# A change to a kernel

A Trainium2 kernel in raw Bass. Each change is traced through the code before it is run; then its result is given, and at the end why.

## The inputs

From the reference program:

~~~python
kernel_name = 'mk_vit_tower_d1_tok_img768_r4_dde462'
~~~

The reference program's inputs, by name, type and shape:

~~~text
x: float32 [2, 3, 64, 64]
L0_tok_ln_gamma: float32 [144]
L0_tok_ln_beta: float32 [144]
L0_tok_W: float32 [144, 192]
L0_tok_b: float32 [192]
L0_attn_W_attn: float32 [192, 576]
L0_attn_b_attn: float32 [576]
L0_attn_W_proj: float32 [192, 192]
L0_attn_b_proj: float32 [192]
L0_ffn_router_w: float32 [192, 4]
L0_ffn_router_b: float32 [4]
L0_ffn_w1: float32 [4, 192, 192]
L0_ffn_b1: float32 [4, 192]
L0_ffn_w2: float32 [4, 192, 192]
L0_ffn_b2: float32 [4, 192]
~~~

## The kernel

This version passes the check below. Parts that the changes do not touch are left out, as marked.

~~~python
import concourse.bass as bass
from concourse import mybir
from contextlib import ExitStack
def vit_tower(nc, x, tok_gamma, tok_beta, tok_w, tok_b, w_attn, b_attn, w_proj, b_proj,
              router_w, router_b, w1, b1, w2, b2, out):
    fp32 = mybir.dt.float32
    fp32r = mybir.dt.float32r
    bf16 = mybir.dt.bfloat16
    ALU = mybir.AluOpType
    ACT = mybir.ActivationFunctionType
    AX = mybir.AxisListType
    P = 128
    B, C, IMG, _ = x.shape
    PATCH = 4
    SHIFT = PATCH // 2
    G = IMG // PATCH
# ... lines 17 to 21 left out
    D = tok_w.shape[1]
    DB = D - P
    S = G * G
    TPB = S // P
    NT = B * TPB
    TOK = B * S
# ... lines 28 to 34 left out
    NE, HID = router_w.shape[1], w1.shape[2]
    NH = NE * HID
# ... lines 37 to 43 left out
    PREFILL = {("max_t", 0): 2, ("x2_t", 2): 2, ("qkv", 2): 2, ("qkv", 3): 1, ("pv", 2): 3, ("max_t", 4): 1, ("max_t", 5): 5,
               ("x3_t", 0): 2, ("x3_t", 1): 2}
    OFF = float(2 ** 30)
    ctx = ExitStack()
    with ctx:
        def sb(name, shape, dt=fp32):
            return ctx.enter_context(nc.sbuf_tensor(name, shape, dt))
        def sem(name):
            return ctx.enter_context(nc.semaphore(name))
# ... lines 53 to 56 left out
        tokens = sb("tokens", [P, NT, F])
# ... lines 58 to 63 left out
        gb_planes = sb("gb_planes", [2, F])
        gb = sb("gb", [P, 2, 2])
        minus_mean = sb("minus_mean", [P, P])
        ones = sb("ones", [P, P])
# ... lines 68 to 81 stand in the diff
        b2_both = sb("b2_both", [P, D], fp32r)
        ident = sb("ident", [P, P])
        ident_r = sb("ident_r", [P, P], fp32r)
        ident_b = sb("ident_b", [P, P], bf16)
        later = sb("later", [P, P], bf16)
        expert_rows = sb("expert_rows", [NE, NH])
# ... lines 88 to 90 left out
        first_wins = sb("first_wins", [P, TPB, NE])
        stats = sb("stats", [P, NT, 6])
        mv = sb("mv", [P, NT, 2])
        var_eps = sb("var_eps", [P, NT])
        rstd = sb("rstd", [P, NT])
# ... lines 96 to 101 stand in the diff
        qk_t = sb("qk_t", [P, NG, 4, TOK], fp32r)
        v_aug = sb("v_aug", [P, NT, H, 2, HS])
        neg_max = sb("neg_max", [P, 2, TPB, HG])
        max_parts = sb("max_parts", [P, 2, TPB, 2, 2, SLOT], fp32r)
        probs = sb("probs", [P, 2, HG * (S + P)])
        QB = S // 32
        ctx_q = sb("ctx_q", [P, 2, QB, 2, HS])
# ... lines 109 to 114 stand in the diff
        onehot_t = sb("onehot_t", [P, TOK], fp32r)
        hidden = sb("hidden", [P, B, HC, S])
        skip = sb("skip", [P, NT, D])
        result = sb("result", [P, NT, D])
        big = [ctx.enter_context(nc.psum_tensor(f"big{i}", [P, 3 * 512], fp32)) for i in range(2)]
        small = [ctx.enter_context(nc.psum_tensor(f"small{i}", [P, 512], fp32)) for i in range(2)]
        def order(text):
            return [(stage, int(n)) for stage, n in (use.split() for use in text.split(","))]
        ORDER = order(
            "centre 0, tok_t 0, const 0, tok 0, tok_t 1, tok_t 2, tok 1, tok 2, x2_t 0, x2_t 1, qkv 0, qkv 1,"
            "turn 0, turn 1, scores 0, scores 1, max_t 0, v 0, expo 0, x2_t 2, max_t 1, qkv 2, scores 2,"
            "qkv 3, pv 0, turn 2, expo 1, max_t 2, v 1, turn 3, pv 1, expo 2, scores 3, pv 2, scores 4,"
            "max_t 3, proj 0, expo 3, max_t 4, scores 5, expo 4, max_t 5, x3_t 0, expo 5, pv 3, route 0, pv 4,"
            "hidden 0, onehot_t 0, pv 5, more 0, more 1, proj 1, mask 0, mask 1, mask 2, y 0, x3_t 1, y 1,"
            "route 1, hidden 1, more 2, onehot_t 1, more 3, mask 3, mask 4, mask 5, y 2, y 3")
# ... lines 130 to 136 stand in the diff
            "t_stats 0, centre 0, t_var 0, t_stats 1, t_stats 2, t_var 1, h 0, h_stats 0, h_var 0, h 1,"
            "h_stats 1, h_norm 0, h_var 1, t_stats 3, t_var 2, h_norm 1, h 2, h 3, low_q 0, low_k 0, bias 0,"
# ... lines 139 to 145 stand in the diff
            "clear 0, root 0, slots 0, root 1, root 2, root 3, root 4, root 5, clear 2, causal 0, clear 1,"
            "causal 1, causal 2, root 6, skip 0, causal 3, causal 4, causal 5, root 7, skip 1")
        BIG_STAGES = ("qkv", "turn", "scores", "expo", "hidden")
        BIG = [use for use in ORDER if use[0] in BIG_STAGES and use != ("qkv", NT - 1)]
        SMALL_STAGES = ("tok_t", "tok", "x2_t", "v", "max_t", "pv", "proj", "x3_t", "route", "onehot_t", "y")
        SECOND = order(
            "tok_t 1, x2_t 2, qkv 3, v 0, v 1, x3_t 0, route 0, onehot_t 0, y 1, y 3, proj 0, y 0")
        PAIR = (("tok_t", TPB), ("tok", TPB))
        SMALL = [[use for use in ORDER if (use[0] in SMALL_STAGES and use not in PAIR or use == ("qkv", NT - 1))
# ... lines 155 to 157 left out
        ROOTS = [use for use in DVE_ORDER if use[0] in ("t_var", "h_var", "o_var")]
# ... lines 159 to 169 left out
        tokens_in = [sem(f"tokens_in{t}") for t in range(NT)]
        tokw_in, qkvw_in, projw_in, rw_in = sem("tokw_in"), sem("qkvw_in"), sem("projw_in"), sem("rw_in")
# ... lines 172 to 198 left out
        hidden_full = sem("hidden_full")
        v_done = sem("v_done")
        qkvw_zero, xn_tail, xf_done = sem("qkvw_zero"), sem("xn_tail"), sem("xf_done")
        weights_hi, weights_lo = sem("weights_hi"), sem("weights_lo")
# ... lines 203 to 209 stand in the diff
        onehot_zero = sem("onehot_zero")
        hidden_done = sem("hidden_done")
        skip_done = sem("skip_done")
        result_done = sem("result_done")
# ... lines 214 to 216 left out
        h_in, h_out, logit_in, max_done = sem("h_in"), sem("h_out"), sem("logit_in"), sem("max_done")
        warm_set, recip_done, proj_zero = sem("warm_set"), sem("recip_done"), sem("proj_zero")
        block = ctx.enter_context(nc.Block())
        def tok_area(t):
            if t < TPB:
                return small[small_use(("tok", t))[0]][:, 0:D]
            return big[0][:, 1024 + D * (t - TPB):1024 + D * (t - TPB) + D]
        def q_area(t):
            if t == NT - 1:
                return small[small_use(("qkv", t))[0]][:, 0:D]
            return big[big_use(("qkv", t))[0]][:, 0:D]
        def k_area(t):
            if t == NT - 1:
                return small[small_use(("qkv", t))[0]][:, D:2 * D]
            return big[big_use(("qkv", t))[0]][:, 512:512 + D]
        def x3_area(b):
            w, _ = small_use(("x3_t", b))
            return small[w][:, :].rearrange("p (t n) -> p t n", t=TPB)
        def xn_count(stage, n):
            if stage == "o_norm":
                return NT + TPB * (n + 1)
            return NORMS.index((stage, n)) + 1
        def stats_count(stage, n):
            if stage == "o_stats":
                return 2 * NT + n + 1
# ... lines 242 to 244 left out
        def q_ready(t):
            if t == NT - 1:
# ... lines 247 to 249 left out
        def k_ready(t):
            if t == NT - 1:
# ... lines 252 to 254 left out
        def cols(t):
            return slice(P * t, P * t + P)
# ... lines 257 to 260 left out
        def load_chunks(queue, dst, rows, done, blocks=1):
            for c, p0, r0, r1 in ((0, 0, 0, P), (1, 0, P, D), (1, DB, P, D)):
                d = dst[p0:p0 + r1 - r0, c, :]
                if blocks > 1:
                    d = d.rearrange("d (e n) -> d e n", e=blocks)
                queue.dma_start(d, rows(slice(r0, r1))).then_inc(done, 16)
        @block.sync
        def _(sp):
            x_rows = x.rearrange("b c (i r) w -> b i c (r w)", r=PATCH)
            for b in range(B):
                sp.dma_start(img[b:B * G:B, :, :].rearrange("i (c r) w -> i c (r w)", c=C),
                             x_rows[b]).then_inc(img_in, 16)
            sp.dma_start(first_up[:, :, SHIFT:PATCH, :], x[:, :, 0:SHIFT, :]).then_inc(first_in, 16)
            planes = tok_w.rearrange("(q c) n -> c q n", c=F // 16)
            sp.dma_start(tokw[:, 0, :], planes[0:P // 16]).then_inc(tokw_in, 16)
            sp.wait_ge(tokw_zero, 1)
            sp.dma_start(tokw[P - FB:, 1, :], planes[P // 16:]).then_inc(tokw_in, 16)
            sp.wait_ge(tokw_zero, 2)
            sp.dma_start(tok_bias[0:1, :], tok_b.rearrange("(a n) -> a n", a=1)).then_inc(bias_row_in, 16)
            sp.wait_ge(patches_done, 4)
            for t in (0, 2, 3):
                regroup(sp, t)
            sp.dma_start(qkvw[:, 0, :], w_attn[0:P]).then_inc(qkvw_in, 16)
            sp.dma_start(qkvw[0:DB, 1, :], w_attn[P:D]).then_inc(qkvw_in, 16)
            sp.wait_ge(qkvw_zero, 1)
            sp.dma_start(qkvw[DB:DB + 1, 1, :], b_attn.rearrange("(a n) -> a n", a=1)).then_inc(qkvw_in, 16)
# ... lines 287 to 293 stand in the diff
            sp.wait_ge(proj_zero, 1)
            heads = w_proj.rearrange("(g j d) n -> j d g n", g=NG, j=HG)
            for j in range(HG):
                p0 = 2 * HS * j
# ... lines 298 to 309 stand in the diff
                sp.wait_ge(result_done, t + 1)
                sp.dma_start(out[t // TPB, cols(t % TPB), :], result[:, t, :]).then_inc(out_done, 16)
            sp.wait_ge(out_done, 16 * NT)
        @block.gpsimd
        def _(pool):
            step = [0]
            def link(ins):
                step[0] += 1
                ins.then_inc(pool_step, 1)
                pool.wait_ge(pool_step, step[0])
            for n, vec in enumerate((tok_gamma, tok_beta)):
                pool.dma_start(gb_rows[n:n + 1, :], vec.rearrange("(a n) -> a n", a=1)).then_inc(gb_in, 16)
            link(nc.gpsimd.memset(ident[:], 0.0))
            link(nc.gpsimd.affine_select(out=ident[:], in_=ident[:], compare_op=ALU.not_equal, fill=1.0,
                                         base=0, pattern=[[-1, P]], channel_multiplier=1))
            nc.gpsimd.tensor_copy(ident_b[:], ident[:]).then_inc(idents, 1)
            link(nc.gpsimd.memset(minus_half[:], -0.5))
            link(nc.gpsimd.memset(new_rows[:], 1.0))
            link(nc.gpsimd.affine_select(out=new_rows[:], in_=new_rows[:], compare_op=ALU.is_ge, fill=0.0,
                                         base=FB - P, pattern=[[0, 1]], channel_multiplier=1))
            link(nc.gpsimd.memset(later[:], 0.0))
            nc.gpsimd.affine_select(out=later[:], in_=later[:], compare_op=ALU.is_ge, fill=MASKED,
                                    base=0, pattern=[[-1, P]], channel_multiplier=1).then_inc(consts, 1)
            for e in range(NE):
                link(nc.gpsimd.memset(first_wins[:, :, e:e + 1], float(NE - e)))
# ... lines 335 to 343 stand in the diff
                elif n == 2:
                    link(nc.gpsimd.memset(expert_rows[:], 0.0))
                    ev = expert_rows[:].rearrange("e (f n) -> e f n", f=NE)
                    nc.gpsimd.affine_select(out=ev, in_=ev, compare_op=ALU.not_equal, fill=OFF, base=0,
                                            pattern=[[-1, NE], [0, HID]], channel_multiplier=1).then_inc(expert_set, 1)
# ... lines 349 to 351 left out
            def root(n):
                stage, t = ROOTS[n]
                if stage == "o_var":
                    t0, t1 = TPB * t, TPB * t + TPB
                else:
                    t0, t1 = t, (t + 1 if t < TPB else NT)
# ... lines 358 to 360 left out
            def causal(u):
                pool.wait_ge(exp_done, u + 1)
                on = probs[:, u % 2, 0:HG * S].rearrange("p (g q) -> p g q", g=HG)[:, :, 0:P]
                off = probs[:, u % 2, HG * S:].rearrange("p (g q) -> p g q", g=HG)
# ... lines 365 to 368 left out
            def skips(b):
                pool.wait_ge(xn_done, xn_count("o_norm", b))
                s = slice(TPB * b, TPB * b + TPB)
                nc.gpsimd.tensor_tensor(skip[:, s, :], h[:, s, :], xn[:, s, 0:D], ALU.add)\
# ... lines 373 to 390 left out
        def _(act):
            for b in range(B):
                rows = x[b, :, SHIFT:IMG - SHIFT, :].rearrange("c (i r) w -> i c (r w)", r=PATCH)
                act.dma_start(img_up[B + b:B * G:B, :, :].rearrange("i (c r) w -> i c (r w)", c=C),
                              rows).then_inc(up_in, 16)
# ... lines 396 to 401 left out
            nc.scalar.activation(gb[:], small[w][:, 0:4].rearrange("p (c v) -> p c v", c=2), ACT.Copy)\
# ... lines 403 to 405 left out
            for c in range(2):
                nc.scalar.activation(tokw_scaled[:, c, :], tokw[:, c, :], ACT.Copy, scale=gb[:, c, 0:1])\
                    .then_inc(w_scaled, 1)
            def rows_cleared(n):
                if n == 0:
                    zeros = warm[:, 0:NH // 2].unsqueeze(1).to_broadcast([P, 2, NH // 2])
                    nc.scalar.activation(w1_lo[0:DB, 1, :].rearrange("p (a n) -> p a n", a=2), zeros[0:DB],
                                         ACT.Copy).then_inc(rows_zero, 1)
                elif n == 1:
                    nc.scalar.activation(onehot_t[:], warm[:, 0:TOK], ACT.Copy).then_inc(ffn_rows_zero, 1)
                else:
                    nc.scalar.activation(b2_both[:], warm[:, 0:D], ACT.Copy).then_inc(ffn_rows_zero, 1)
            def small_in(what):
                w, n = small_use(what)
                act.wait_ge(small_full[w], n + 1)
                return w
            def tok_turned(t):
                if t < TPB:
                    w = small_in(("tok_t", t))
                    nc.scalar.activation(ft[:, :, cols(t)], small[w][:, 0:2 * P].rearrange("p (c q) -> p c q", c=2),
                                         ACT.Copy).then_inc(ft_done, 1)
                else:
                    act.wait_ge(pair_turned, 1)
                    nc.scalar.activation(ft[:, :, S:2 * S].rearrange("p c (t q) -> p c t q", t=TPB),
                                         big[1][:, 0:512].rearrange("p (t c q) -> p c t q", t=TPB, c=2),
                                         ACT.Copy).then_inc(ft_done, 1)
            def x_high(b):
                small_in(("x3_t", b))
                c = slice(S * b, S * b + S)
                nc.scalar.activation(xt[:, 0:2, c].rearrange("p c (t q) -> p c t q", t=TPB),
                                     x3_area(b).rearrange("p t (c q) -> p c t q", c=2), ACT.Copy)\
                    .then_inc(xhi_done, TPB)
            def x_again(n, t0, t1):
                act.wait_ge(xhi_done, n)
                c = slice(P * t0, P * t1)
                nc.scalar.activation(xt[DB:, 3, c], xt[DB:, 1, c].bitcast(fp32), ACT.Copy)\
                    .then_inc(xagain_done, t1 - t0)
            def high_q(t):
                act.wait_ge(*q_ready(t))
                if t >= 2:
                    a2, n2 = big_use(("turn", t - 2))
                    act.wait_ge(big_full[a2], n2 + 1)
                q = q_area(t).rearrange("p (n d) -> p n d", n=H)
                nc.scalar.activation(halves[:, t % 2, 0:H, 1:3, :], q.unsqueeze(2).to_broadcast([P, H, 2, HS]),
                                     ACT.Copy).then_inc(hi_done, 1)
            def high_k(t):
                act.wait_ge(*k_ready(t))
                k = k_area(t).rearrange("p (n d) -> p n d", n=H)
                nc.scalar.activation(halves[:, t % 2, H:2 * H, 1:4:2, :],
                                     k.unsqueeze(2).to_broadcast([P, H, 2, HS]), ACT.Copy).then_inc(hi_done, 1)
            def values_in(b):
                w = small_in(("v", b))
                v = small[w][:, 0:TPB * D].rearrange("p (t n d) -> p t n d", t=TPB, n=H)
                nc.scalar.activation(v_aug[:, TPB * b:TPB * b + TPB, :, 0, :], v, ACT.Copy).then_inc(v_done, 1)
            def turned_halves(t):
                a, m = big_use(("turn", t))
                for g in (0, 2):
# ... lines 463 to 466 left out
                    nc.scalar.activation(qk_t[:, g, :, cols(t)],
                                         big[a][:, 512 * g:512 * g + 512].rearrange("p (n q) -> p n q", n=4),
                                         ACT.Copy).then_inc(turned[g], 1)
            def max_rows(u):
                w = small_in(("max_t", u))
                b, g = u // NG, u % NG
                for r0 in (0, SLOT):
                    nc.scalar.activation(qk_t[r0:r0 + 2, g, 0:2, S * b:S * b + S],
                                         small[w][r0:r0 + 2, :].rearrange("p (n q) -> p n q", n=2),
                                         ACT.Copy).then_inc(maxt_done, 1)
# ... lines 477 to 483 left out
            def gelu(n):
# ... lines 485 to 487 left out
                nc.scalar.activation(hidden[:, b, c:c + 2, :],
                                     big[a][:, S * c:S * (c + 2)].rearrange("p (c q) -> p c q", c=2),
                                     ACT.Gelu).then_inc(hidden_done, 1)
            for stage, n in ACT_ORDER:
                if stage == "tok_t":
                    tok_turned(n)
# ... lines 494 to 502 stand in the diff
                if stage == "x2_t":
                    w = small_in(("x2_t", n))
                    if n < TPB:
                        nc.scalar.activation(xf[:, :, cols(n)], small[w][:, 0:2 * P].rearrange("p (c q) -> p c q", c=2),
                                             ACT.Copy).then_inc(xf_done, 1)
                    else:
                        nc.scalar.activation(xf[:, :, S:2 * S].rearrange("p c (t q) -> p c t q", t=TPB),
                                             small[w][:, :].rearrange("p (t c q) -> p c t q", t=TPB, c=2),
                                             ACT.Copy).then_inc(xf_done, TPB)
                if stage == "const":
                    act.wait_ge(const_full, 1)
                    nc.scalar.activation(tok_const[:], big[0][:, 512:512 + D], ACT.Copy).then_inc(const_done, 1)
                if stage == "zeros":
                    rows_cleared(n)
                if stage == "high_q":
                    high_q(n)
                if stage == "high_k":
                    high_k(n)
                if stage == "v":
                    values_in(n)
                if stage == "turn":
                    turned_halves(n)
                if stage == "max_t":
                    max_rows(n)
                if stage == "exp":
                    exps(n)
                if stage == "x3_t":
# ... lines 530 to 535 left out
        def _(dve):
            step = [0]
            def link(ins):
                step[0] += 1
                ins.then_inc(dve_step, 1)
                dve.wait_ge(dve_step, step[0])
            def small_in(what):
                w, n = small_use(what)
                dve.wait_ge(small_full[w], n + 1)
                return w
# ... lines 546 to 551 left out
            nc.vector.memset(qkvw[DB:, 1, :], 0.0).then_inc(qkvw_zero, 1)
# ... lines 553 to 578 left out
            def variances(stage, n, eps):
                if stage == "o_var":
                    t0, t1 = TPB * n, TPB * n + TPB
                    dve.wait_ge(stats_done, stats_count("o_stats", t1 - 1))
                else:
                    t0, t1 = n, (n + 1 if n < TPB else NT)
# ... lines 585 to 589 left out
                nc.vector.tensor_scalar(var_eps[:, t0:t1], mv[:, t0:t1, 1], eps, None,
                                        ALU.add).then_inc(var_done, 1)
            def normalise(src, t, width):
                nc.vector.tensor_scalar(xn[:, t, 0:width], src, mv[:, t, 0:1], rstd[:, t:t + 1],
                                        ALU.subtract, ALU.mult).then_inc(xn_done, 1)
            def low_halves(lo, w, hi, c):
                rows = slice(0 if c == 0 else DB, P)
                return nc.vector.tensor_tensor(lo[rows, c, :], w[rows, c, :], hi[rows, c, :].bitcast(fp32),
                                               ALU.subtract)
            def x_low(b):
                dve.wait_ge(xhi_done, TPB * (b + 1))
                c = slice(S * b, S * b + S)
                for rows, src, k, hi in ((slice(0, P), slice(0, P), 2, 0), (slice(0, DB), slice(DB, P), 1, 1)):
                    nc.vector.tensor_tensor(
                        xt[rows, k, c].rearrange("p (t q) -> p t q", t=TPB),
                        x3_area(b)[src, :, P * hi:P * hi + P],
                        xt[src, hi, c].bitcast(fp32).rearrange("p (t q) -> p t q", t=TPB),
                        ALU.subtract).then_inc(xlo_done, 1)
            def low_q(t):
                dve.wait_ge(hi_done, 2 * t + (2 if t == NT - 1 else 1))
                q = q_area(t).rearrange("p (n d) -> p n d", n=H)
                nc.vector.tensor_tensor(halves[:, t % 2, 0:H, 3, :], q, halves[:, t % 2, 0:H, 1, :].bitcast(fp32),
                                        ALU.subtract).then_inc(lo_done, 1)
            def low_k(t):
                dve.wait_ge(hi_done, 2 * t + 2)
                k = k_area(t).rearrange("p (n d) -> p n d", n=H)
                nc.vector.tensor_tensor(halves[:, t % 2, H:2 * H, 2, :], k,
                                        halves[:, t % 2, H:2 * H, 1, :].bitcast(fp32),
                                        ALU.subtract).then_inc(lo_done, 1)
            def turned_halves(t):
                a, _ = big_use(("turn", t))
                dve.wait_ge(turn_full, 2 * t + 2)
                nc.vector.tensor_copy(qk_t[:, 1, :, cols(t)],
# ... lines 623 to 635 left out
            def parts(u):
                if u >= 2:
                    w, n = small_use(("max_t", u - 2))
# ... lines 639 to 643 left out
                link(nc.vector.tensor_copy(high, whole))
                nc.vector.tensor_tensor(low, whole, high.bitcast(fp32), ALU.subtract).then_inc(max_split, 1)
            def context(u):
                w = small_in(("pv", u))
                p, pair, half = u % 2, u % NG // 2, u % NG % 2
                nc.vector.transpose(ctx_q[:, p, :, :, :].rearrange("p n o d -> p (n o d)"), small[w][:, 0:S])\
# ... lines 650 to 653 left out
                nc.vector.tensor_tensor(ctx_n[:, pair, :, half, :], ctx_q[:, p, :, 0, :],
                                        recip[:, p, :].unsqueeze(2).to_broadcast([P, QB, HS]),
# ... lines 656 to 661 left out
            def attention_out(b):
                w = small_in(("proj", b))
                dve.wait_ge(h_in, TPB * (b + 1))
                s = slice(TPB * b, TPB * b + TPB)
                nc.vector.tensor_tensor(h[:, s, :], small[w][:, 0:TPB * D].rearrange("p (t d) -> p t d", t=TPB),
                                        h[:, s, :], ALU.add).then_inc(h_out, 1)
                dve.wait_ge(h_out, b + 1)
                for t in range(TPB * b, TPB * b + TPB):
                    nc.vector.bn_stats(stats[:, t, :], h[:, t, :]).then_inc(stats_done, 1)
# ... lines 671 to 681 stand in the diff
                nc.vector.tensor_tensor(onehot[:, s, :, 0:NE], tie[:, s, :].unsqueeze(2).to_broadcast([P, TPB, 2, NE]),
                                        best[:, s].unsqueeze(2).unsqueeze(3).to_broadcast([P, TPB, 2, NE]), ALU.is_equal)\
                    .then_inc(onehot_done, 1)
            def onehot_rows(b):
                w = small_in(("onehot_t", b))
                s = slice(S * b, S * b + S)
                nc.vector.tensor_scalar(xt[0:NE, 3, s], small[w][0:NE, 0:S], 1.0, None,
                                        ALU.subtract).then_inc(onehott_done, 1)
                nc.vector.tensor_copy(onehot_t[0:32 + NE, s], small[w][0:32 + NE, 0:S]).then_inc(onehott_done, 1)
            def last_sum(t):
                w = small_in(("y", t))
                dve.wait_ge(skip_done, t // TPB + 1)
                nc.vector.tensor_tensor(result[:, t, :], small[w][:, 0:D], skip[:, t, :],
                                        ALU.add).then_inc(result_done, 1)
# ... lines 696 to 705 stand in the diff
                                        ALU.subtract).then_inc(bias_split, 1)
                nc.vector.memset(xt[0:DB, 3, :].bitcast(fp32), 1.0).then_inc(ones_set, 1)
            for stage, n in DVE_ORDER:
                if stage == "centre":
# ... lines 710 to 712 left out
                    nc.vector.tensor_tensor(tokw_centred[:, 0, :], big[0][:, 0:D], tokw_scaled[:, 0, :],
                                            ALU.add).then_inc(w_centred, 1)
                    nc.vector.scalar_tensor_tensor(tokw_centred[:, 1, :], big[0][:, 0:D], new_rows[:, 0:1],
                                                   tokw_scaled[:, 1, :], ALU.mult, ALU.add).then_inc(w_centred, 1)
# ... lines 717 to 723 left out
                if stage == "h":
                    if n < TPB:
                        small_in(("tok", n))
# ... lines 727 to 730 left out
                    nc.vector.scalar_tensor_tensor(h[:, n, :], tok_area(n), rstd[:, n:n + 1], tok_const[:],
                                                   ALU.mult, ALU.add).then_inc(h_in, 1)
# ... lines 733 to 744 left out
                if stage == "turn":
                    turned_halves(n)
                if stage == "wide":
                    wide_maxima(n)
                if stage == "narrow":
                    narrow_maxima(n)
                if stage == "parts":
                    if n == 0:
                        dve.wait_ge(consts, 2)
                    parts(n)
                if stage == "ctx":
                    context(n)
                if stage == "o_sum":
                    attention_out(n)
                if stage == "o_var":
                    variances(stage, n, EPS)
                if stage == "o_norm":
                    dve.wait_ge(rstd_done, root_count("o_var", n))
                    for t in range(TPB * n, TPB * n + TPB):
                        normalise(h[:, t, :], t, D)
# ... lines 765 to 779 stand in the diff
                if stage == "onehot_t":
                    onehot_rows(n)
                if stage == "y":
                    last_sum(n)
        @block.tensor
        def _(pe):
            def read_by(what):
                stage, n = what
                return {
                    "tok_t": (ft_done, n + 1), "tok": (h_in, n + 1),
                    "x2_t": (xf_done, n + 1 if n < TPB else NT),
                    "qkv": (lo_done, 2 * n + 2), "turn": (turned[0], n + 1),
                    "scores": (max_done, 2 * n + 2), "max_t": (maxt_done, 2 * n + 2),
                    "expo": (exp_done, n + 1), "pv": (pv_read, n + 1),
                    "proj": (h_out, n + 1),
                    "x3_t": (xlo_done, 2 * (n + 1)), "route": (logit_in, n + 1),
                    "onehot_t": (onehott_done, 2 * n + 2), "hidden": (hidden_done, HC // 2 * (n + 1)),
                    "y": (result_done, n + 1), "v": (v_done, n + 1),
                }[stage]
            def ready(what):
                w, n = small_use(what)
                if n:
                    pe.wait_ge(*read_by(SMALL[w][n - 1]))
                return w
            def big_ready(what):
                a, n = big_use(what)
                if n:
                    last = BIG[2 * (n - 1) + a]
                    pe.wait_ge(*read_by(last))
                    if last[0] == "turn":
# ... lines 810 to 812 left out
            def mm(o, l, r, start=True, stop=True, **k):
                return nc.tensor.matmul(o, l, r, start=start, stop=stop, **k)
# ... lines 815 to 821 left out
            def products(c0, c1, w_hi, w_lo):
                return [(k, w[:, c, c0:c1]) for k, c, w in
                        ((0, 0, w_hi), (0, 0, w_lo), (2, 0, w_hi), (1, 1, w_hi), (3, 1, w_lo))]
            def rows_out(t):
                for c in range(2):
                    last = mm(tok_area(t), ft[:, c, cols(t)], tokw_centred[:, c, :], start=(c == 0), stop=(c == 1))
                return last
            def qkv(t, o, c0, c1):
                for c in range(2):
                    last = mm(o, xf[:, c, cols(t)], qkvw[:, c, c0:c1], start=(c == 0), stop=(c == 1))
                return last
            def turn_halves(t):
                a = big_ready(("turn", t))
# ... lines 835 to 846 left out
            def qk(hd, which, b, c0, c1):
                r = SLOT * (hd % 2)
                return qk_t[r:r + SLOT, hd // HG, 2 * which + hd % HG // 2, S * b + c0:S * b + c1]
            def scores(u):
# ... lines 851 to 857 left out
                areas = [(big[a][:, 0:512].rearrange("p (g k) -> p g k", g=2), S, P),
                         (big[a][:, 512:1024].rearrange("p (g k) -> p g k", g=2), S, P),
                         (big[a][:, 1024:1536].rearrange("p (g k) -> p g k", g=HG), P, 0)]
                for area, width, q0 in areas:
                    if held and held[0] == "scores" and width == P:
                        pe.wait_ge(max_done, 2 * held[1] + 2)
                    mm(area[:, :, width - P:width], ident_b[:],
                       later[:].unsqueeze(1).to_broadcast([P, 512 // width, P]), skip_group_check=True)
                pe.wait_ge(turned[g], TPB * (b + 1))
                for n, odd, j in ((2, 1, 0), (0, 0, 0), (2, 1, 1), (0, 0, 1), (1, 1, 0), (1, 1, 1), (2, 0, 0), (2, 0, 1)):
# ... lines 868 to 871 left out
                    last = mm(area[:, (2 * odd if n == 2 else 0) + j, :], qk(hd, 0, b, q0, q0 + P),
# ... lines 873 to 878 left out
            def max_rows(u):
                w = ready(("max_t", u))
                pe.wait_ge(max_split, u + 1)
                for i in range(TPB):
                    for n in range(2):
                        c = S * n + P * i
                        last = nc.tensor.transpose(
                            small[w][0:SLOT + 2, c:c + P].bitcast(fp32r),
                            max_parts[:, u % 2, i, n, :, :].rearrange("p o s -> p (o s)")[:, 0:SLOT + 2], ident_r[:])
                last.then_inc(small_full[w], 1)
            def shifted_scores(u):
# ... lines 890 to 892 left out
                def place(j, k0):
                    c = (512 * (j % 2) + S * (j // 2)) if k0 == 0 else 1024 + P * (2 * (j % 2) + j // 2)
                    return big[a][:, c:c + S - k0]
                for k0, j in ((P, 0), (P, 2), (0, 1), (0, 0), (0, 3), (0, 2), (P, 1), (P, 3)):
# ... lines 897 to 901 left out
                    last = mm(place(j, k0), qk(hd, 1, b, k0, k0 + P), qk(hd, 0, b, k0, S),
# ... lines 903 to 906 left out
            def values(u):
# ... lines 908 to 911 left out
                for k in range(TPB):
                    pe.wait_ge(causal_done, 2 * u + k + 1)
                    for j in range(HG):
                        n = 2 * (j % 2) + j // 2
                        c = S * n if k == 0 else HG * S + P * n
                        last = mm(small[w][32 * j:32 * j + 32, P * k:S],
                                  v_aug[:, TPB * b + k, HG * g + j, :, :].rearrange("p s d -> p (s d)"),
                                  probs[:, u % 2, c:c + S - P * k], start=(k == 0), stop=(k == 1), skip_group_check=True)
                last.then_inc(small_full[w], 1)
            def project(b):
                w = ready(("proj", b))
                pe.wait_ge(pv_out, 2 * (b + 1))
                for t in range(TPB):
                    for pair in range(2):
                        last = mm(small[w][:, D * t:D * t + D], ctx_t[:, b, pair, cols(t)], projw[:, pair, :],
                                  start=(pair == 0), stop=(pair == 1))
                last.then_inc(small_full[w], 1)
            def hidden_in(b, chunks):
                a, _ = big_use(("hidden", b))
                s = slice(S * b, S * b + S)
                for c in chunks:
                    o = big[a][:, S * c:S * c + S]
                    for n, (k, w) in enumerate(products(P * c, P * c + P, w1_hi, w1_lo)[0:4]):
                        mm(o, w, xt[:, k, s], start=(c % 2 == 0 and n == 0), skip_group_check=True)
            def mask_experts(n):
# ... lines 937 to 939 left out
                s = slice(S * b, S * b + S)
                for c in (c0, c0 + 1):
                    k, w = products(P * c, P * c + P, w1_hi, w1_lo)[4]
                    last = mm(big[a][:, S * c:S * c + S], w, xt[:, k, s], start=False, skip_group_check=True)
                last.then_inc(hidden_full, 1)
            def experts_out(t):
# ... lines 946 to 948 left out
                mm(small[w][:, 0:D], onehot_t[:, cols(t)], b2_both[:], stop=False)
                for c in range(HC):
                    if c % 2 == 0:
                        pe.wait_ge(hidden_done, (HC * b + c) // 2 + 1)
                    last = mm(small[w][:, 0:D], hidden[:, b, c, cols(t % TPB)], w2_sb[:, c, :],
                              start=False, stop=(c == HC - 1))
                last.then_inc(small_full[w], 1)
            def keep_warm(n):
                for i in range(n):
                    mm(big[1][:, 1024:1536], warm[:, 0:P], warm[:])
# ... lines 959 to 963 left out
            nc.tensor.transpose(small[w][:, 0:2], gb_planes[:, 0:P], ident[0:2, 0:2]).then_inc(gb_full, 1)
            nc.tensor.transpose(small[w][:, 2:4], gb_planes[:, F - P:F], ident[0:2, 0:2]).then_inc(gb_full, 1)
            keep_warm(EARLY)
            pe.wait_ge(gb_done, 1)
            for stage, n in ORDER:
                if (stage, n) in PREFILL:
                    if (stage, n) in BIG:
                        o = big[big_ready((stage, n))][:, 0:512]
                    else:
                        o = small[ready((stage, n))][:, :]
                    for i in range(PREFILL[stage, n]):
                        mm(o, warm[:, 0:P], warm[:])
                if stage == "centre":
                    pe.wait_ge(mean_set, 2)
                    pe.wait_ge(w_scaled, 2)
                    for c in range(2):
                        last = mm(big[0][:, 0:D], minus_mean[:], tokw_scaled[:, c, :], start=(c == 0), stop=(c == 1))
                    last.then_inc(colmean_full, 1)
                if stage == "const":
# ... lines 983 to 986 left out
                    for c in range(2):
                        mm(o, gb[:, c, 1:2].to_broadcast([P, P]), tokw[:, c, :], start=(c == 0), stop=False)
                    mm(o, ones[:], tok_bias[:], start=False).then_inc(const_full, 1)
                if stage == "tok_t":
                    if n < TPB:
                        w = ready(("tok_t", n))
                        turn_tokens(small[w][:, 0:2 * P], n).then_inc(small_full[w], 1)
# ... lines 994 to 1006 left out
                if stage == "x2_t":
                    w = ready(("x2_t", n))
                    pe.wait_ge(xn_tail, 2)
                    tiles = (n,) if n < TPB else range(n, NT)
                    pe.wait_ge(xn_done, xn_count("h_norm", tiles[-1]))
                    for t in tiles:
                        last = turn_rows(small[w][:, 2 * P * (t - n):], t, P)
                    last.then_inc(small_full[w], 1)
                if stage == "qkv":
                    pe.wait_ge(qkvw_in, 16 * 3)
                    (ready if n == NT - 1 else big_ready)(("qkv", n))
# ... lines 1018 to 1023 left out
                    if n < NT - 1:
                        qkv(n, q_area(n), 0, D).then_inc(q_full, 1)
                        qkv(n, k_area(n), D, 2 * D).then_inc(k_ready(n)[0], 1)
                    else:
                        w, _ = small_use(("qkv", n))
                        qkv(n, small[w][:, 0:2 * D], 0, 2 * D).then_inc(small_full[w], 1)
                if stage == "v":
                    w = ready(("v", n))
                    pe.wait_ge(xf_done, TPB * (n + 1))
                    for i in range(TPB):
                        last = qkv(TPB * n + i, small[w][:, D * i:D * i + D], 2 * D, 3 * D)
                    last.then_inc(small_full[w], 1)
                if stage == "turn":
                    if n == 0:
                        pe.wait_ge(h_in, NT)
# ... lines 1039 to 1043 left out
                if stage == "max_t":
# ... lines 1045 to 1052 left out
                if stage == "x3_t":
                    w = ready(("x3_t", n))
                    pe.wait_ge(xn_done, xn_count("o_norm", n))
                    for i in range(TPB):
                        last = turn_rows(x3_area(n)[:, i, :], TPB * n + i, D - P)
# ... lines 1058 to 1071 stand in the diff
                    pe.wait_ge(onehot_done, n + 1)
                    for i in range(TPB):
                        last = nc.tensor.transpose(
                            small[w][0:32 + NE, P * i:P * i + P],
# ... lines 1076 to 1083 stand in the diff
                    c = 2 + 2 * (n % 2)
                    hidden_in(n // 2, (c, c + 1))
                if stage == "mask":
                    pe.wait_ge(expert_in, 16 * 3)
# ... lines 1088 to 1094 stand in the diff
        'L0_attn_W_proj', 'L0_attn_b_proj', 'L0_ffn_router_w', 'L0_ffn_router_b', 'L0_ffn_w1', 'L0_ffn_b1',
        'L0_ffn_w2', 'L0_ffn_b2']
def kernel(**inputs):
# ... lines 1098 to 1111 left out
~~~

## The check

Each version is built for the chip and then run in the instruction-level simulator with its race detector on. The run must end, and the outputs must be finite and agree with the reference within bounds. A version can fail by a data race, a semaphore race, a deadlock, NaN or inf, wrong values, a read of memory that it has not written, or a refusal by the build. The simulator fills memory that was never written with NaN and refuses most reads of bytes that still belong to an earlier tile.

## Change 1, to the kernel above

~~~diff
--- before.py
+++ after.py
@@ -68,14 +68,13 @@
         new_rows = sb("new_rows", [P, 1])
         qkvw = sb("qkvw", [P, 2, 3 * D])
         rw = sb("rw", [P, 2, NE])
-        rw_hi = sb("rw_hi", [P, 2, NE], fp32r)
-        rw_lo = sb("rw_lo", [P, 2, NE], fp32r)
+        rw_bias = sb("rw_bias", [P, NE])
         w1_sb = sb("w1_sb", [P, 2, NH])
         w1_hi = sb("w1_hi", [P, 2, NH], fp32r)
         w1_lo = sb("w1_lo", [P, 2, NH], fp32r)
         NB = NH // DB
-        bias_in = sb("bias_in", [DB, NB + 1])
-        bias_parts = sb("bias_parts", [DB, 2, NB + 1], fp32r)
+        bias_in = sb("bias_in", [DB, NB])
+        bias_parts = sb("bias_parts", [DB, 2, NB], fp32r)
         projw = sb("projw", [P, 2, D])
         w2_sb = sb("w2_sb", [P, HC, D])
         b2_sb = sb("b2_sb", [NE, D])
@@ -96,6 +95,7 @@
         xn = sb("xn", [P, NT, 2 * P])
         xf = sb("xf", [P, 2, TOK])
         xt = sb("xt", [P, 4, TOK], fp32r)
+        xs = sb("xs", [P, 2, TOK])
         ft = sb("ft", [P, 2, TOK])
         h = sb("h", [P, NT, D])
         halves = sb("halves", [P, 2, 2 * H, 4, HS], fp32r)
@@ -109,6 +109,7 @@
         recip = sb("recip", [P, 2, QB])
         ctx_n = sb("ctx_n", [P, 2, QB, 2, HS])
         ctx_t = sb("ctx_t", [P, B, 2, S])
+        logits = sb("logits", [P, NT, NE])
         best = sb("best", [P, NT])
         tie = sb("tie", [P, NT, NE])
         onehot = sb("onehot", [P, NT, 2, 32])
@@ -130,7 +131,7 @@
         ACT_ORDER = order(
             "zeros 0, tok_t 0, const 0, tok_t 1, tok_t 2, x2_t 0, x2_t 1, high_q 0, high_k 0, high_q 1,"
             "high_k 1, w1_high 0, turn 0, turn 1, zeros 2, zeros 1, w1_high 1, max_t 0, v 0, x2_t 2, exp 0,"
-            "high_q 2, high_k 2, max_t 1, high_q 3, high_k 3, turn 2, exp 1, max_t 2, v 1, rw_high 0, turn 3,"
+            "high_q 2, high_k 2, max_t 1, high_q 3, high_k 3, turn 2, exp 1, max_t 2, v 1, b2_high 0, turn 3,"
             "exp 2, max_t 3, exp 3, max_t 4, exp 4, max_t 5, x3_t 0, exp 5, gelu 0, gelu 1, gelu 2, x3_t 1,"
             "gelu 3, gelu 4, gelu 5")
         DVE_ORDER = order(
@@ -139,7 +140,7 @@
             "h_stats 2, low_q 1, h_stats 3, low_k 1, turn 0, h_var 2, turn 1, wide 0, narrow 0, parts 0,"
             "wide 1, h_norm 2, narrow 1, h_norm 3, parts 1, w1_low 0, w1_low 1, low_q 2, wide 2, low_k 2,"
             "narrow 2, parts 2, low_q 3, low_k 3, ctx 0, turn 2, turn 3, ctx 1, wide 3, narrow 3, parts 3,"
-            "ctx 2, wide 4, narrow 4, rw_low 0, parts 4, o_sum 0, o_var 0, wide 5, narrow 5, parts 5,"
+            "ctx 2, wide 4, narrow 4, b2_low 0, parts 4, o_sum 0, o_var 0, wide 5, narrow 5, parts 5,"
             "o_norm 0, x3_t 0, ctx 3, route 0, ctx 4, ctx 5, onehot_t 0, o_sum 1, o_var 1, o_norm 1, y 0,"
             "x3_t 1, y 1, route 1, onehot_t 1, y 2, y 3")
         POOL_ORDER = order(
@@ -203,7 +204,7 @@
         bias_loaded, bias_split = sem("bias_loaded"), sem("bias_split")
         tokw_zero, rows_zero, ffn_rows_zero = sem("tokw_zero"), sem("rows_zero"), sem("ffn_rows_zero")
         bias_zero, bias_hi, expert_in = sem("bias_zero"), sem("bias_hi"), sem("expert_in")
-        expert_set, rw_rows_in = sem("expert_set"), sem("rw_rows_in")
+        expert_set, xs_done = sem("expert_set"), sem("xs_done")
         xhi_done, xagain_done, xlo_done = sem("xhi_done"), sem("xagain_done"), sem("xlo_done")
         wide_scores, odd_scores, even_shifted = sem("wide_scores"), sem("odd_scores"), sem("even_shifted")
         onehot_done, onehott_done = sem("onehot_done"), sem("onehott_done")
@@ -287,7 +288,9 @@
             w1_v = w1.rearrange("e d n -> d e n")
             load_chunks(sp, w1_sb, lambda r: w1_v[r], w1_in, NE)
             sp.wait_ge(bias_split, 1)
-            load_chunks(sp, rw, lambda r: router_w[r], rw_in)
+            sp.dma_start(rw[:, 0, :], router_w[0:P]).then_inc(rw_in, 16)
+            sp.dma_start(rw[DB:, 1, :], router_w[P:D]).then_inc(rw_in, 16)
+            sp.dma_start(rw_bias[:], router_b.rearrange("(a e) -> a e", a=1).to_broadcast([P, NE])).then_inc(rw_in, 16)
             sp.dma_start(b2_sb[:], b2).then_inc(b2_in, 16)
             sp.dma_start(w2_sb[:], w2.rearrange("e n d -> (e n) d").rearrange("(c p) d -> p c d", p=P))\
                 .then_inc(w2_in, 16)
@@ -298,12 +301,10 @@
                 sp.dma_start(projw[p0:p0 + HS, :, :], heads[j][:, 0:NG:2, :]).then_inc(projw_in, 16)
                 sp.dma_start(projw[p0 + HS:p0 + 2 * HS, 0, :], heads[j][:, 1, :]).then_inc(projw_in, 16)
             sp.dma_start(projw[HS:HS + 1, 1, :], b_proj.rearrange("(a n) -> a n", a=1)).then_inc(projw_in, 16)
-            sp.wait_ge(rows_zero, 2)
+            sp.wait_ge(rows_zero, 1)
             for i in range(2):
-                sp.dma_start(rw_lo[NE + i:NE + i + 1, 1, :].bitcast(fp32),
-                             bias_parts[0:NE, i, NB:].bitcast(fp32)).then_inc(rw_rows_in, 16)
                 sp.dma_start(w1_lo[NE + i:NE + i + 1, 1, :].bitcast(fp32),
-                             bias_parts[:, i, 0:NB].bitcast(fp32)).then_inc(expert_in, 16)
+                             bias_parts[:, i, :].bitcast(fp32)).then_inc(expert_in, 16)
             sp.wait_ge(expert_set, 1)
             sp.dma_start(w1_lo[0:NE, 1, :].bitcast(fp32), expert_rows[:]).then_inc(expert_in, 16)
             for t in range(NT):
@@ -335,9 +336,8 @@
             nc.gpsimd.memset(bias_in[:], 0.0).then_inc(bias_zero, 1)
             pool.wait_ge(bias_zero, 1)
             with nc.allow_non_contiguous_dma(reason="small vectors"):
-                pool.dma_start(bias_in[:, 0:NB],
+                pool.dma_start(bias_in[:],
                                b1.rearrange("e n -> (e n)").rearrange("(p c) -> p c", c=NB)).then_inc(bias_loaded, 16)
-                pool.dma_start(bias_in[0:NE, NB:], router_b.rearrange("(p c) -> p c", c=1)).then_inc(bias_loaded, 16)
             def clear(n):
                 if n == 0:
                     nc.gpsimd.memset(max_parts[:].bitcast(fp32), 0.0).then_inc(consts, 1)
@@ -494,9 +494,7 @@
                 if stage == "w1_high":
                     act.wait_ge(w1_in, 16 * 3)
                     nc.scalar.activation(w1_hi[:, n, :], w1_sb[:, n, :], ACT.Copy).then_inc(weights_hi, 1)
-                if stage == "rw_high":
-                    act.wait_ge(rw_in, 16 * 3)
-                    nc.scalar.activation(rw_hi[:], rw[:], ACT.Copy).then_inc(weights_hi, 1)
+                if stage == "b2_high":
                     act.wait_ge(b2_in, 16)
                     act.wait_ge(ffn_rows_zero, 2)
                     nc.scalar.activation(b2_both[0:NE, :], b2_sb[:], ACT.Copy).then_inc(weights_hi, 1)
@@ -671,11 +669,14 @@
             def route(b):
                 w = small_in(("route", b))
                 s = slice(TPB * b, TPB * b + TPB)
-                logit = small[w][:, 0:TPB * NE].rearrange("p (t e) -> p t e", t=TPB)
+                logit = logits[:, s, :]
+                dve.wait_ge(rw_in, 16 * 3)
+                nc.vector.tensor_tensor(logit, small[w][:, 0:TPB * NE].rearrange("p (t e) -> p t e", t=TPB),
+                                        rw_bias[:].unsqueeze(1).to_broadcast([P, TPB, NE]), ALU.add).then_inc(logit_in, 1)
+                dve.wait_ge(logit_in, b + 1)
                 top = best[:, s].unsqueeze(2).to_broadcast([P, TPB, NE])
                 link(nc.vector.tensor_reduce(best[:, s], logit, AX.X, ALU.max))
-                nc.vector.tensor_tensor(tie[:, s, :], logit, top, ALU.is_equal).then_inc(logit_in, 1)
-                dve.wait_ge(logit_in, b + 1)
+                link(nc.vector.tensor_tensor(tie[:, s, :], logit, top, ALU.is_equal))
                 link(nc.vector.tensor_tensor(tie[:, s, :], tie[:, s, :], first_wins[:], ALU.mult))
                 link(nc.vector.tensor_reduce(best[:, s], tie[:, s, :], AX.X, ALU.max))
                 dve.wait_ge(onehot_zero, 1)
@@ -696,10 +697,9 @@
             nc.vector.memset(xn[:, :, D:D + 1], 1.0).then_inc(xn_tail, 1)
             nc.vector.memset(xn[:, :, D + 1:], 0.0).then_inc(xn_tail, 1)
             nc.vector.memset(projw[:], 0.0).then_inc(proj_zero, 1)
-            nc.vector.memset(rw_lo[0:DB, 1, :].bitcast(fp32), 0.0).then_inc(rows_zero, 1)
             nc.vector.memset(onehot[:], 0.0).then_inc(onehot_zero, 1)
             def bias_halves():
-                dve.wait_ge(bias_loaded, 16 * 2)
+                dve.wait_ge(bias_loaded, 16)
                 nc.vector.tensor_copy(bias_parts[:, 0, :], bias_in[:]).then_inc(bias_hi, 1)
                 dve.wait_ge(bias_hi, 1)
                 nc.vector.tensor_tensor(bias_parts[:, 1, :], bias_in[:], bias_parts[:, 0, :].bitcast(fp32),
@@ -765,15 +765,17 @@
                 if stage == "w1_low":
                     dve.wait_ge(weights_hi, n + 1)
                     low_halves(w1_lo, w1_sb, w1_hi, n).then_inc(weights_lo, 1)
-                if stage == "rw_low":
-                    dve.wait_ge(weights_hi, 4)
-                    for c in range(2):
-                        low_halves(rw_lo, rw, rw_hi, c).then_inc(weights_lo, 1)
+                if stage == "b2_low":
+                    dve.wait_ge(weights_hi, 3)
                     dve.wait_ge(ffn_rows_zero, 2)
                     nc.vector.tensor_tensor(b2_both[32:32 + NE, :], b2_sb[:], b2_both[0:NE, :].bitcast(fp32),
                                             ALU.subtract)\
                         .then_inc(weights_lo, 1)
                 if stage == "x3_t":
+                    small_in(("x3_t", n))
+                    c = slice(S * n, S * n + S)
+                    nc.vector.tensor_copy(xs[:, :, c].rearrange("p c (t q) -> p c t q", t=TPB),
+                                          x3_area(n).rearrange("p t (c q) -> p c t q", c=2)).then_inc(xs_done, 1)
                     x_low(n)
                 if stage == "route":
                     route(n)
@@ -1058,14 +1060,13 @@
                     last.then_inc(small_full[w], 1)
                 if stage == "route":
                     w = ready(("route", n))
-                    pe.wait_ge(weights_lo, 4)
-                    pe.wait_ge(rw_rows_in, 16 * 2)
-                    pe.wait_ge(xlo_done, 2 * (n + 1))
-                    pe.wait_ge(xagain_done, TPB * (n + 1))
+                    pe.wait_ge(rw_in, 16 * 3)
+                    pe.wait_ge(xs_done, n + 1)
                     for i in range(TPB):
                         o = small[w][:, NE * i:NE * i + NE]
-                        for j, (k, rws) in enumerate(products(0, NE, rw_hi, rw_lo)):
-                            last = mm(o, xt[:, k, cols(TPB * n + i)], rws, start=(j == 0), stop=(j == 4))
+                        c = cols(TPB * n + i)
+                        mm(o, xs[:, 0, c], rw[:, 0, :], stop=False)
+                        last = mm(o, xs[DB:, 1, c], rw[DB:, 1, :], start=False)
                     last.then_inc(small_full[w], 1)
                 if stage == "onehot_t":
                     w = ready(("onehot_t", n))
@@ -1076,8 +1077,10 @@
                             onehot[:, TPB * n + i, :, :].rearrange("p c e -> p (c e)")[:, 0:32 + NE], ident[:])
                     last.then_inc(small_full[w], 1)
                 if stage == "hidden":
-                    pe.wait_ge(weights_hi, 4)
-                    pe.wait_ge(weights_lo, 5)
+                    pe.wait_ge(weights_hi, 3)
+                    pe.wait_ge(weights_lo, 3)
+                    pe.wait_ge(xlo_done, 2 * (n + 1))
+                    pe.wait_ge(xagain_done, TPB * (n + 1))
                     big_ready(("hidden", n))
                     hidden_in(n, (0, 1))
                 if stage == "more":
@@ -1088,7 +1091,7 @@
                     mask_experts(n)
                 if stage == "y":
                     pe.wait_ge(w2_in, 16)
-                    pe.wait_ge(weights_lo, 5)
+                    pe.wait_ge(weights_lo, 3)
                     experts_out(n)
                 keep_warm(FILL.get((stage, n), 0))
 _INS = ['x', 'L0_tok_ln_gamma', 'L0_tok_ln_beta', 'L0_tok_W', 'L0_tok_b', 'L0_attn_W_attn', 'L0_attn_b_attn',
~~~

### Trace

1. The diff, hunk by hunk.
   - Declarations: `rw_hi`/`rw_lo` go; `rw_bias` [P, NE] comes; `bias_in` and `bias_parts` lose a column; `xs` [P, 2, TOK] and `logits` [P, NT, NE] come.
   - Orders: `rw_high`/`rw_low` become `b2_high`/`b2_low` in the same places. `rw_rows_in` becomes `xs_done`.
   - sync: three router DMAs on `rw_in`; the `rw_lo` row DMAs go; the `rows_zero` wait is 1.
   - gpsimd: one bias DMA fewer.
   - scalar: `rw_hi` copy removed.
   - vector: `route` adds the bias into `logits`; the `rw_lo` memset goes; the `bias_loaded` wait is 16; `b2_low` waits for 3; `x3_t` gains a copy from PSUM into `xs`.
   - tensor: `route` takes two fp32 products; waits in `hidden` and `y` change.

2. Sizes. `x3_area` splits 512 columns into TPB = 2 tiles, so S = 256 and NT = 4, TOK = 512. `small[w][:, D:2 * D]` and the D−P offsets fit D = 192, DB = 64. `xs` costs 2·512·4 = 4096 bytes per partition, `logits` and `rw_bias` a few dozen; the removed tensors give a little back. Many declarations are left out, so no total can be formed.

3. Router weights. `rw[:, 0, :]` gets rows 0–127 and `rw[DB:, 1, :]` rows 128–191, 64 partitions for 64 rows. `rw_bias` is a repeated DRAM source, with each partition of the destination named once. Three increments make 48, matching `rw_in, 16 * 3` on both readers. `rw[0:DB, 1, :]` is now never written; is it read? The only second-chunk read is `rw[DB:, 1, :]`, so no.

4. Bias rows. `bias_in` is [64, NB], one DMA gives 16, and the wait is `16`. `bias_halves` writes both halves of `bias_parts`; sync waited on `bias_split` before sending `bias_parts[:, i, :]`. `rows_zero` is now raised once, by `zeros 0` over `w1_lo[0:DB, 1, :]`, and the wait is 1. `expert_in` still gets 2 + 1 DMAs, 48, as `mask` needs.

5. Weight counts. `weights_hi`: `w1_high 0`, `w1_high 1`, `b2_high 0` give 1, 2, 3. `w1_low n` waits n + 1, `b2_low` 3, `hidden` 3. `weights_lo`: 1, 2 from `w1_low`, 3 from `b2_low`; `hidden` and `y` wait 3. `b2_high` keeps its waits on `b2_in` and `ffn_rows_zero`. The waits that left `route` (`xlo_done`, `xagain_done`) reappear in `hidden` before `hidden_in`, with the same values. No count is unreachable.

6. Router products. `xs` second chunk comes from `x3_area` columns 128–255, which `turn_rows(..., D - P)` fills from feature 64 on; `x_low` likewise treats partitions 64–127 of it as the tail. So `xs[DB:, 1, c]` holds features 128–191, matching `rw[DB:, 1, :]`. For i = 0 the first product has start true and stop false, the second start false and stop true; i = 1 repeats at columns NE on. Its start clears the bank's written-bits, but i = 0 is already complete. The K = 64 product at row 64 shares rows with the K = 128 one, so they are not disjoint row tiles. Operands are fp32 in SBUF on both sides.

7. `route` on vector. The add reads `small[w]` once and SBUF `rw_bias` after `rw_in` 48; `logit_in` goes to b + 1 and is awaited before the reduce. After that `tie` and `best` are linked. `read_by("route")` waits `logit_in` n + 1, and the add is now the sole reader of that bank. This closes. PE's wait on `xs_done` n + 1 covers the `xs` write for that b.

8. The new copy in `x3_t`. Vector: `small_in(("x3_t", n))` waits only `small_full[w]`, then `tensor_copy(xs..., x3_area(n)...)` reads all 512 columns of `small[w]`, one full bank on 128 partitions. Who else reads that bank? Scalar's `x_high(b)`: `small_in(("x3_t", b))`, then `activation(xt[:, 0:2, c]..., x3_area(b)...)`, also the full bank. For n = 0 both engines are released by the same `small_full[w]` value. Does anything order them?

9. The former vector read stood behind `dve.wait_ge(xhi_done, TPB * (b + 1))` in `x_low`: value 2 for b = 0, 4 for b = 1, so scalar had finished. The new copy stands before `x_low`, hence before that wait. In the other direction, scalar would need to wait on `xs_done`; that name is new and the diff adds no wait on it in the scalar block, its only waiter being PE's `route`. Lines 530–535 are left out but unchanged, so they cannot name it. Vector's previous stage, `o_norm 0`, waits `rstd_done` and precedes the transposes; it orders nothing after them. For n = 1, the stages are `y 0, x3_t 1` on vector and `gelu 2, x3_t 1` on scalar: again only `small_full`.

10. Are two reads harmless? The Trainium skill's PSUM page says ScalarE reading and VectorE reading one bank and quadrant at once raises `PSUM_COLLISION`, and that colliding readers mostly get wrong data. The kernel respects this elsewhere: `low_q` waits `2 * t + 2` for t = NT − 1, where q and k share one small bank, though `high_k` only reads there. `turned_halves` splits engines by bank (g = 0, 2 against 1). So the unordered pair is a bank conflict, met for n = 0 and n = 1.

11. Reuse of that bank by PE. `read_by("x3_t")` is `xlo_done` 2(n + 1), raised by vector after the copy in queue order, and `x_low` depends on scalar having finished. Reuse closes.

12. Weighing. Counts, shapes and the router arithmetic hold together. What stands is the `xs` copy, sharing its release with `x_high` on one bank without any ordering between scalar and vector. No schedule-independent deadlock or value fault competes with it. The forecast is a PSUM bank conflict at `x3_t 0`; the doubt left is whether the detector counts a read against a read.

Verdict before the run: it fails with a data race (chance of passing: 24 in 100).

### Result

The version failed with a data race.

~~~text
PsumBankConflict: PSUM bank conflict (core 0): Activation READ(small1) and the earlier DVE READ(small1) both use PSUM bank 7, partitions 0-31, and nothing orders them: the earlier instruction is DVE instruction #112 and engine Activation is only synchronized with DVE instructions through #111.
Prior Instruction I-541 : DVE TensorCopy wait:S[small_full1]>=7 out=[dt.float32@xs_set:[[1024, 128], [512, 2], [1, 256]]] in=[dt.float32@small1_set:[[512, 128], [128, 2], [256, 2], [1, 128]]]  update:S[xs_done]++1
Current Instruction I-292 : ACT Activation out=[dt.float32r@xt_set:[[2048, 128], [512, 2], [1, 256]]] in=[dt.float32@small1_set:[[512, 128], [128, 2], [256, 2], [1, 128]], 0, 1, 0] func=ActivationFunctionType.Copy  update:S[xhi_done]+=2
~~~

## Trying a fix

Steps 8 to 10 found it: the message's DVE TensorCopy (`small_full1` >= 7, raising `xs_done`) is the new copy, and its ACT Activation (`xhi_done` += 2) is `x_high`; both read `small1`, bank 7. The copy needs `x_low`'s `xhi_done` wait before it; moved after `x_low`, it would follow the `xlo_done` that frees the bank.

~~~diff
--- before.py
+++ after.py
@@ -773,5 +773,5 @@
                         .then_inc(weights_lo, 1)
                 if stage == "x3_t":
-                    small_in(("x3_t", n))
+                    dve.wait_ge(xhi_done, TPB * (n + 1))
                     c = slice(S * n, S * n + S)
                     nc.vector.tensor_copy(xs[:, :, c].rearrange("p c (t q) -> p c t q", t=TPB),
~~~

`x_high` waits for `small_full` itself, so its `xhi_done` of 2 for n = 0 and 4 for n = 1 also tells the vector engine that the transposes have landed. `x_low` already waited for these values right after the copy, so no new deadlock arises, and `xlo_done` still follows the copy. No space is added. The remaining risk is a later fault that the first one hid, such as a router tie decided differently or a wait dropped from `route`. Chance of passing: 83 in 100.

The patched version passed the check.

The pass confirms that the added wait orders the two bank reads, and that no later fault showed behind them; the patched version was not run on a chip. The patch cures the fault: the copy stays before `x_low`, so `xlo_done` still covers it. It gives up any overlap of the copy with `x_high`, which the bank forbids anyway. `x_low`'s own wait now repeats the same count.

## Why change 1 failed

The deciding rule is on the Trainium skill's PSUM page: two engines on one bank and quadrant must be ordered, read against read included. Before the change, `dve.wait_ge(xhi_done, TPB * (b + 1))` in `x_low` stood ahead of the vector engine's reads of `x3_area(b)`.

A chip would be harmed when the reads overlap: that page reports `PSUM_COLLISION` and mostly wrong data for colliding readers. This kernel was not run on one.

The trace in hindsight. Steps 8 to 10 decided it and hold. The sizes in step 2 agree with the printed access patterns: `xs` has 1024 elements per partition, 4096 bytes, and S is 256.

Step 6 rested on a guess about `turn_rows`, whose body is left out; the failing run's message says nothing about it, while the patched version keeps the same router products and passes. Step 12's doubt, whether the detector counts a read against a read, is settled: it does. The conflict at n = 1 was not reported; the failing run shows one pair, and the patched wait covers both values of n.

To carry over. When a change adds an access, even a read, to a PSUM bank and quadrant that another engine also uses, check that waits order the two accesses, directly or through other engines; a shared wait on the producer does not order its two readers, and an existing wait protects only accesses issued after it.
